# Two layers of grouped-query cross-attention with residual and layer norm

A Trainium2 kernel in raw Bass, and a series of changes to it. Each change is traced through the code, then its result is given.

The kernel runs 32 units (two layers of 16 batch blocks) through a software pipeline in which phase t computes scores of unit t, transposed scores of unit t-2, and the value product, output projection and normalisation of units t-2 to t-5. Queries, keys and row maxima are split into three bf16 parts, mostly on gpsimd; queries and keys pass through `q_scratch` and `k_scratch` in DRAM and return stacked into `q_stack` and `k_stack`. The tensor engine projects queries two units ahead and keys and values as `K_PLAN` and `V_PLAN` say, the scalar engine takes the exponentials and reads projections out of PSUM, and the vector engine takes row maxima, normalises and writes the values into `v_ones`. The sync queue issues nearly all DMAs. Counted semaphores, with program order inside each queue, order the five queues and the reuse of rings and PSUM banks.

## The inputs

The reference program's inputs, by name, type and shape:

~~~text
x: float32 [16, 128, 256]
ctx_2048: float32 [16, 128, 256]
mask_Bx1xSxS2_ff0: float32 [16, 1, 128, 128]
L0_xattn_Wq: float32 [256, 256]
L0_xattn_bq: float32 [256]
L0_xattn_Wk: float32 [256, 64]
L0_xattn_bk: float32 [64]
L0_xattn_Wv: float32 [256, 64]
L0_xattn_bv: float32 [64]
L0_xattn_Wo: float32 [256, 256]
L0_xattn_bo: float32 [256]
L0_xattn_gamma: float32 [256]
L0_xattn_beta: float32 [256]
L1_xattn_Wq: float32 [256, 256]
L1_xattn_bq: float32 [256]
L1_xattn_Wk: float32 [256, 64]
L1_xattn_bk: float32 [64]
L1_xattn_Wv: float32 [256, 64]
L1_xattn_bv: float32 [64]
L1_xattn_Wo: float32 [256, 256]
L1_xattn_bo: float32 [256]
L1_xattn_gamma: float32 [256]
L1_xattn_beta: float32 [256]
~~~

## The kernel

This version passes the check below.

~~~python
from contextlib import ExitStack
import concourse.bass as bass
import numpy as np
from concourse import mybir
F32 = mybir.dt.float32
BF16 = mybir.dt.bfloat16
I32 = mybir.dt.int32
ALU = mybir.AluOpType
ACT = mybir.ActivationFunctionType
AX = mybir.AxisListType
P = 128
LAYERS, BATCH, L, S, D = 2, 16, 128, 128, 256
HEADS, KV, HD = 32, 8, 8
GROUP = HEADS // KV
KT = D // P
UNITS = LAYERS * BATCH
PARTS = 3
TERM_ROWS = PARTS * HD * PARTS
MAX_ROW = TERM_ROWS
STACK_ROWS = MAX_ROW + PARTS
RING, KEY_RING, PARTS_RING = 4, 3, 8
STORES = 4
STRIPS, PAIR = 4, 2
STRIP = 32
V_COLS = PAIR * (STRIPS * STRIP + HD)
KVD = KV * HD
SCALE = float(HD) ** -0.5
EPS = 1e-6
TWO_ONES = float(np.array([0x3F803F80], np.uint32).view(np.float32)[0])
CONTEXT_LOADS = (((0, 1), None), ((1, 2), None), ((2, 5), None), ((5, 8), 0), ((8, 11), 1), ((11, 16), 3))
X_T_LOADS = (((0, 1), None), ((1, 2), None), ((2, 4), None), ((4, 8), 1), ((8, 12), 4), ((12, 16), 7))
X_LOADS = (((0, 2), 1), ((2, 5), 2), ((5, 8), 4), ((8, 12), 6), ((12, 16), 9))
ROWS_PHASE, W_O_PHASE, LATER_W_PHASE = 0, 2, 10
K_SLOT, V_SLOT = 3, 5
KV_PLAN = {0: ((2, 2, 2), (3, 4, 4), (4, 6, 6)), 1: ((5, 2, 2), (6, 4, 4), (7, 6, 6)),
           2: ((8, 2, 2), (9, 4, 4), (10, 6, 6))}
K_PLAN = {(t, slot): b for t, plan in KV_PLAN.items() for b, slot, _ in plan}
V_PLAN = {(t, slot): b for t, plan in KV_PLAN.items() for b, _, slot in plan}
for n, late in enumerate(range(11, BATCH)):
    K_PLAN[4 + 2 * n, K_SLOT] = late
    V_PLAN[5 + 2 * n, V_SLOT] = late
O_BANK_PHASES = 2
CLEARED = (0, 4, 8, 12, 16)
CLEAR_STEPS = 1 + LAYERS * PAIR
LAST_PHASE = UNITS + 4
def live(u):
    return 0 <= u < UNITS
def first_layer(u):
    return 0 <= u < BATCH
def need(engine, sem, count):
    if count > 0:
        engine.wait_ge(sem, count)
def group_of(loads, b):
    return next(n for n, ((low, high), _) in enumerate(loads) if low <= b < high)
def q_reads(u):
    return max(4 * u - 2, 0)
def projected(plan, t, slot):
    return 2 + sum((at, s) < (t, slot) for at, s in plan)
def cross_attention(nc, x, x_t, c_t, mask, w_q, w_kv, w_o, b_q, b_k, b_v, rows, out):
    with ExitStack() as ctx:
        def sb(name, shape, dt):
            return ctx.enter_context(nc.sbuf_tensor(name, shape, dt))
        def sem(name):
            return ctx.enter_context(nc.semaphore(name))
        q_scratch = nc.dram_tensor("q_scratch", (UNITS, PARTS, P, KT * L), BF16).ap()
        k_scratch = nc.dram_tensor("k_scratch", (BATCH, PARTS, LAYERS, HD, KV * S), BF16).ap()
        x_sb = sb("x_sb", [P, BATCH, D], F32)
        xT_sb = sb("xT_sb", [P, BATCH, KT, L], F32)
        cT_sb = sb("cT_sb", [P, BATCH, KT, S], F32)
        mask_sb = sb("mask_sb", [P, BATCH, S], F32)
        wq_sb = sb("wq_sb", [P, LAYERS, KT, D], F32)
        wkv_sb = sb("wkv_sb", [P, KT, 2, LAYERS * KVD], F32)
        wo_sb = sb("wo_sb", [P, LAYERS, KT, D], F32)
        bq_sb = sb("bq_sb", [P, LAYERS, KT], F32)
        bq_scaled = sb("bq_scaled", [P, LAYERS, KT], F32)
        bk_sb = sb("bk_sb", [LAYERS * KVD, 1], F32)
        bv_sb = sb("bv_sb", [P, LAYERS, KVD], F32)
        rows_sb = sb("rows_sb", [P, LAYERS, 3, D], F32)
        identf = sb("identf", [P, P], F32)
        qT = sb("qT", [P, 2, KT * L], F32)
        kT = sb("kT", [P, KEY_RING, S], F32)
        q_rest = sb("q_rest", [P, KT * L], F32)
        k_rest = sb("k_rest", [P, S], F32)
        head_q_rest = sb("head_q_rest", [P, L], F32)
        head_k_rest = sb("head_k_rest", [P, S], F32)
        q_parts = sb("q_parts", [P, 2, PARTS, KT * L], BF16)
        k_parts = sb("k_parts", [P, PARTS_RING, PARTS, S], BF16)
        q_stack = sb("q_stack", [P, RING, HEADS, L], BF16)
        k_stack = sb("k_stack", [P, RING, KV, S], BF16)
        row_max = sb("row_max", [P, 2, HEADS], F32)
        max_neg = sb("max_neg", [PARTS * HEADS, L], F32)
        max_rest = sb("max_rest", [HEADS, L], F32)
        max_parts = sb("max_parts", [PARTS * HEADS, 2, L], BF16)
        v_ones = sb("v_ones", [P, LAYERS, BATCH, V_COLS], F32)
        probs = sb("probs", [P, 2, KV, GROUP * L], F32)
        oT_sb = sb("oT_sb", [P, GROUP * L], F32)
        recip = sb("recip", [P, 16, PAIR], F32)
        attn = sb("attn", [P, D], F32)
        attnT = sb("attnT", [P, KT, L], F32)
        x_bo = sb("x_bo", [P, 2, D], F32)
        z = sb("z", [P, D], F32)
        stats = sb("stats", [P, 6], F32)
        mean_var = sb("mean_var", [P, 2], F32)
        var_eps = sb("var_eps", [P, 1], F32)
        minus_half = sb("minus_half", [P, 1], F32)
        rstd = sb("rstd", [P, 1], F32)
        normed = sb("normed", [P, D], F32)
        scaled = sb("scaled", [P, D], F32)
        mask_top = sb("mask_top", [P, 2], F32)
        mask_any = sb("mask_any", [P, 2], F32)
        mask_most = sb("mask_most", [P, 1], F32)
        no_mask_flag = sb("no_mask_flag", [P, 1], I32)
        def bank(name):
            return ctx.enter_context(nc.psum_tensor(name, [P, 512], F32))
        s_bank = [bank("s_bank0"), bank("s_bank1")]
        t_bank = [bank("t_bank0"), bank("t_bank1")]
        oT_bank = bank("oT_bank")
        o_bank = bank("o_bank")
        qk_bank = bank("qk_bank")
        misc_bank = bank("misc_bank")
        weights_loaded = sem("weights_loaded")
        kv_weights_loaded = sem("kv_weights_loaded")
        biases_loaded = sem("biases_loaded")
        bv_loaded = sem("bv_loaded")
        rows_loaded = sem("rows_loaded")
        wo_loaded = sem("wo_loaded")
        later_weights_loaded = sem("later_weights_loaded")
        context_loaded = [sem(f"context_loaded{n}") for n in range(len(CONTEXT_LOADS))]
        x_t_loaded = [sem(f"x_t_loaded{n}") for n in range(len(X_T_LOADS))]
        x_loaded = [sem(f"x_loaded{n}") for n in range(len(X_LOADS))]
        mask_loaded = [sem("mask_loaded0"), sem("mask_loaded1")]
        ident_step = sem("ident_step")
        k_padded = sem("k_padded")
        v_padded = sem("v_padded")
        v_padded_later = sem("v_padded_later")
        bias_scaled = sem("bias_scaled")
        mask_step = sem("mask_step")
        mask_reduced = sem("mask_reduced")
        flag_ready = sem("flag_ready")
        q_projected = sem("q_projected")
        k_projected = sem("k_projected")
        v_projected = sem("v_projected")
        q_read = sem("q_read")
        k_read = sem("k_read")
        v_ready = sem("v_ready")
        head_q_split = sem("head_q_split")
        head_k_split = sem("head_k_split")
        q_split = sem("q_split")
        k_split = sem("k_split")
        q_stored = [sem("q_stored0"), sem("q_stored1")]
        k_stored = [sem(f"k_stored{n}") for n in range(STORES)]
        q_loaded = sem("q_loaded")
        k_loaded = sem("k_loaded")
        scores_ready = sem("scores_ready")
        max_done = sem("max_done")
        maxT_ready = sem("maxT_ready")
        max_negated = sem("max_negated")
        max_split = sem("max_split")
        max_loaded = sem("max_loaded")
        scoresT_ready = sem("scoresT_ready")
        exp_done = sem("exp_done")
        oT_ready = sem("oT_ready")
        oT_copied = sem("oT_copied")
        o_ready = sem("o_ready")
        recip_done = sem("recip_done")
        o_normed = sem("o_normed")
        attnT_ready = sem("attnT_ready")
        attnT_copied = sem("attnT_copied")
        proj_ready = sem("proj_ready")
        x_bo_ready = sem("x_bo_ready")
        norm_step = sem("norm_step")
        rstd_step = sem("rstd_step")
        affine_step = sem("affine_step")
        yT_ready = sem("yT_ready")
        yT_copied = sem("yT_copied")
        y_left = sem("y_left")
        NORM_STEPS = 4
        SPLIT_STEPS = 3
        MAX_STEPS = 4
        def wait_k_split(engine, b):
            if b == 0:
                engine.wait_ge(head_k_split, SPLIT_STEPS)
            else:
                engine.wait_ge(k_split, SPLIT_STEPS * b)
        block = ctx.enter_context(nc.Block())
        @block.sync
        def _(sp):
            def load_context(n):
                (low, high), _ = CONTEXT_LOADS[n]
                sp.dma_start(cT_sb[:, low:high], c_t.rearrange("p (b k) l -> p b k l", b=BATCH)[:, low:high]
                             ).then_inc(context_loaded[n], 16)
            def load_x_t(n):
                (low, high), _ = X_T_LOADS[n]
                sp.dma_start(xT_sb[:, low:high], x_t.rearrange("p (b k) l -> p b k l", b=BATCH)[:, low:high]
                             ).then_inc(x_t_loaded[n], 16)
            def load_x(n):
                (low, high), _ = X_LOADS[n]
                sp.dma_start(x_sb[:, low:high], x[low:high].rearrange("b l d -> l b d")).then_inc(x_loaded[n], 16)
            def store_q(u):
                if u == 0:
                    sp.wait_ge(head_q_split, 2 + SPLIT_STEPS)
                sp.wait_ge(q_split, SPLIT_STEPS * (u + 1))
                sp.dma_start(q_scratch[u].rearrange("a p n -> p a n"), q_parts[:, u % 2]).then_inc(q_stored[u % 2], 16)
            def store_k(b):
                wait_k_split(sp, b)
                need(sp, k_stored[b % STORES], 16 * (b // STORES))
                sp.dma_start(k_scratch[b].rearrange("c a d (h s) -> (a d h) c s", h=KV), k_parts[:, b % PARTS_RING]
                             ).then_inc(k_stored[b % STORES], 16)
            def load_q(u):
                need(sp, scoresT_ready, KV * (u - RING + 1))
                sp.wait_ge(q_stored[u % 2], 16 * (u // 2 + 1))
                need(sp, q_loaded, 16 * u)
                sp.dma_start(q_stack[0:TERM_ROWS, u % RING].rearrange("p h l -> p (h l)"),
                             q_scratch[u].rearrange("a (d h) n -> (a d) (h n)", d=HD).unsqueeze(1)
                             .broadcast_to([PARTS * HD, PARTS, HEADS * L])).then_inc(q_loaded, 16)
            def load_k(u):
                b, layer = u % BATCH, u // BATCH
                if layer == 0:
                    sp.wait_ge(k_stored[b % STORES], 16 * (b // STORES + 1))
                if u == 0:
                    sp.wait_ge(k_padded, 1)
                need(sp, k_loaded, 16 * PARTS * u)
                for part in range(PARTS):
                    sp.dma_start(k_stack[part * HD * PARTS:(part + 1) * HD * PARTS, u % RING].rearrange("p h s -> p (h s)"),
                                 k_scratch[b, :, layer].rearrange("c d n -> d c n")).then_inc(k_loaded, 16)
            def load_max(u):
                sp.wait_ge(max_split, MAX_STEPS * (u + 1))
                need(sp, max_loaded, 16 * u)
                sp.dma_start(q_stack[MAX_ROW:STACK_ROWS, u % RING],
                             max_parts[:, u % 2].rearrange("p (o l) -> p o l", o=1)).then_inc(max_loaded, 16)
            def head():
                sp.dma_start(wq_sb[:, 0], w_q[0].rearrange("(k p) n -> p k n", p=P)).then_inc(weights_loaded, 16)
                load_x_t(0)
                sp.dma_start(wkv_sb[:].rearrange("p k a n -> p k (a n)"),
                             w_kv.rearrange("(k p) n -> p k n", p=P)).then_inc(kv_weights_loaded, 16)
                load_context(0)
                load_x_t(1)
                load_context(1)
                sp.dma_start(bv_sb[:].rearrange("p a n -> p (a n)"), b_v.partition_broadcast(P)).then_inc(bv_loaded, 16)
                store_q(0)
                store_k(0)
                load_q(0)
                load_k(0)
                load_context(2)
                load_x_t(2)
                store_q(1)
                store_k(1)
            def phase(t):
                if live(t + 1):
                    load_q(t + 1)
                    load_k(t + 1)
                u = t - 5
                if live(u) and not first_layer(u):
                    sp.wait_ge(affine_step, 2 * (u + 1))
                    sp.dma_start(out[u - BATCH], x_sb[:, u - BATCH]).then_inc(y_left, 16)
                if live(t - 1):
                    load_max(t - 1)
                for n, (_, at) in enumerate(CONTEXT_LOADS):
                    if at == t:
                        load_context(n)
                for n, (_, at) in enumerate(X_T_LOADS):
                    if at == t:
                        load_x_t(n)
                if t == ROWS_PHASE:
                    sp.dma_start(rows_sb[:].rearrange("p a r n -> p (a r n)"),
                                 rows.partition_broadcast(P)).then_inc(rows_loaded, 16)
                for n, (_, at) in enumerate(X_LOADS):
                    if at == t:
                        load_x(n)
                if t == W_O_PHASE:
                    sp.dma_start(wo_sb[:, 0], w_o[0].rearrange("(k p) n -> p k n", p=P)).then_inc(wo_loaded, 16)
                if t == LATER_W_PHASE:
                    sp.dma_start(wq_sb[:, 1], w_q[1].rearrange("(k p) n -> p k n", p=P)).then_inc(later_weights_loaded, 16)
                    sp.dma_start(wo_sb[:, 1], w_o[1].rearrange("(k p) n -> p k n", p=P)).then_inc(later_weights_loaded, 16)
                if live(t + 2):
                    store_q(t + 2)
                for slot in range(KV):
                    if (t, slot) in K_PLAN:
                        store_k(K_PLAN[t, slot])
            head()
            for t in range(LAST_PHASE + 1):
                phase(t)
            sp.wait_ge(y_left, 16 * BATCH)
            for n in range(STORES):
                sp.wait_ge(k_stored[n], 16 * BATCH // STORES)
            for n in range(2):
                sp.wait_ge(q_stored[n], 16 * UNITS // 2)
        @block.gpsimd
        def _(pool):
            def split(f, rest, parts, step, done):
                need(pool, step, done)
                nc.gpsimd.tensor_tensor(rest, f, parts[0], ALU.subtract).then_inc(step, 1)
                nc.gpsimd.tensor_tensor(parts[1], f, parts[0], ALU.subtract).then_inc(step, 1)
                pool.wait_ge(step, done + 2)
                nc.gpsimd.tensor_tensor(parts[2], rest, parts[1], ALU.subtract).then_inc(step, 1)
            def split_q(u):
                pool.wait_ge(q_read, q_reads(u + 1))
                n = L if u == 0 else KT * L
                split(qT[:, u % 2, 0:n], q_rest[:, 0:n], [q_parts[:, u % 2, a, 0:n] for a in range(PARTS)],
                      q_split, SPLIT_STEPS * u)
            def split_k(b):
                pool.wait_ge(k_read, 2 * (b + 1))
                split(kT[:, b % KEY_RING], k_rest[:], [k_parts[:, b % PARTS_RING, a] for a in range(PARTS)],
                      k_split, SPLIT_STEPS * (b - 1))
            def split_max(u):
                parts, done = max_parts[:, u % 2], MAX_STEPS * u
                pool.wait_ge(max_negated, u + 1)
                need(pool, max_loaded, 16 * (u - 1))
                nc.gpsimd.tensor_copy(parts, max_neg[:]).then_inc(max_split, 1)
                pool.wait_ge(max_split, done + 1)
                nc.gpsimd.tensor_tensor(max_rest[:], max_neg[0:HEADS], parts[0:HEADS], ALU.subtract).then_inc(max_split, 1)
                pool.wait_ge(max_split, done + 2)
                nc.gpsimd.tensor_tensor(parts[0:2 * HEADS], max_neg[0:2 * HEADS], parts[0:2 * HEADS], ALU.subtract
                                        ).then_inc(max_split, 1)
                pool.wait_ge(max_split, done + 3)
                nc.gpsimd.tensor_tensor(parts[0:HEADS], max_rest[:], parts[0:HEADS], ALU.subtract).then_inc(max_split, 1)
            def add_bias(u):
                layer, b = u // BATCH, u % BATCH
                if u == 0:
                    pool.wait_ge(rows_loaded, 16)
                if layer == 0:
                    pool.wait_ge(x_loaded[group_of(X_LOADS, b)], 16)
                else:
                    pool.wait_ge(affine_step, 2 * (b + 1))
                need(pool, norm_step, NORM_STEPS * (u - 2) + 1)
                nc.gpsimd.tensor_tensor(x_bo[:, u % 2], x_sb[:, b], rows_sb[:, layer, 0], ALU.add).then_inc(x_bo_ready, 1)
            def inverse_deviation(u):
                pool.wait_ge(norm_step, NORM_STEPS * u + 3)
                nc.gpsimd.tensor_scalar(var_eps[:], mean_var[:, 1:2], EPS, None, ALU.add).then_inc(rstd_step, 1)
                pool.wait_ge(rstd_step, 2 * u + 1)
                nc.gpsimd.tensor_tensor(rstd[:], var_eps[:], minus_half[:], ALU.pow).then_inc(rstd_step, 1)
            def affine(u):
                layer, b = u // BATCH, u % BATCH
                pool.wait_ge(norm_step, NORM_STEPS * (u + 1))
                nc.gpsimd.tensor_tensor(scaled[:], normed[:], rows_sb[:, layer, 1], ALU.mult).then_inc(affine_step, 1)
                pool.wait_ge(affine_step, 2 * u + 1)
                pool.wait_ge(x_bo_ready, u + 1)
                nc.gpsimd.tensor_tensor(x_sb[:, b], scaled[:], rows_sb[:, layer, 2], ALU.add).then_inc(affine_step, 1)
            def clear_values(n):
                low, high = CLEARED[n + 1:n + 3]
                nc.gpsimd.memset(v_ones[:, :, low:high], 0.0).then_inc(v_padded_later, 1)
                pool.wait_ge(v_padded_later, n * CLEAR_STEPS + 1)
                for layer in range(LAYERS):
                    for a in range(PAIR):
                        first = a * STRIPS * STRIP + PAIR * HD + a
                        nc.gpsimd.memset(v_ones[:, layer, low:high, first:first + 3 * STRIP + 1:STRIP], 1.0
                                         ).then_inc(v_padded_later, 1)
            def head():
                nc.gpsimd.memset(identf[:], 0.0).then_inc(ident_step, 1)
                nc.gpsimd.memset(minus_half[:], -0.5)
                pool.wait_ge(ident_step, 1)
                nc.gpsimd.affine_select(out=identf[:], in_=identf[:], compare_op=ALU.not_equal, fill=1.0, base=0,
                                        pattern=[[-1, P]], channel_multiplier=1).then_inc(ident_step, 1)
                clear_values(0)
                clear_values(1)
                split_q(0)
                pool.wait_ge(mask_step, 2)
                nc.gpsimd.partition_all_reduce(mask_any[:], mask_top[:], P, bass.bass_isa.ReduceOp.max
                                               ).then_inc(mask_reduced, 1)
                split_q(1)
                split_k(1)
                clear_values(2)
            def phase(t):
                if live(t - 5):
                    affine(t - 5)
                if live(t - 1):
                    split_max(t - 1)
                if live(t - 4):
                    inverse_deviation(t - 4)
                if live(t - 3):
                    add_bias(t - 3)
                if live(t + 2):
                    split_q(t + 2)
                for slot in range(KV):
                    if (t, slot) in K_PLAN:
                        split_k(K_PLAN[t, slot])
            head()
            for t in range(LAST_PHASE + 1):
                phase(t)
        @block.scalar
        def _(act):
            def exp(u, kv):
                act.wait_ge(scoresT_ready, KV * u + kv + 1)
                if kv == 0:
                    need(act, oT_ready, u - 1)
                nc.scalar.activation(probs[:, u % 2, kv], t_bank[kv % 2][:], ACT.Exp).then_inc(exp_done, 1)
            def read_q(u, k, bank):
                layer = u // BATCH
                act.wait_ge(q_projected, 1 if u == 0 else 2 * (u + 1))
                if k == 0 and u >= 2:
                    act.wait_ge(q_split, SPLIT_STEPS * (u - 1))
                    act.wait_ge(q_stored[u % 2], 16 * (u // 2))
                    if u == 2:
                        act.wait_ge(head_q_split, 2 + SPLIT_STEPS)
                for q in (qT[:, u % 2, k * L:(k + 1) * L], q_parts[:, u % 2, 0, k * L:(k + 1) * L]):
                    nc.scalar.activation(q, bank[:, k * L:(k + 1) * L], ACT.Identity,
                                         bias=bq_scaled[:, layer, k:k + 1], scale=SCALE).then_inc(q_read, 1)
            def read_k(b, source):
                act.wait_ge(k_projected, b + 1)
                if b >= KEY_RING:
                    wait_k_split(act, b - KEY_RING)
                if b >= PARTS_RING:
                    act.wait_ge(k_stored[b % STORES], 16 * ((b - PARTS_RING) // STORES + 1))
                for k in (kT[:, b % KEY_RING], k_parts[:, b % PARTS_RING, 0]):
                    nc.scalar.activation(k, source[:, 0:S], ACT.Identity, bias=bk_sb[:, 0:1]).then_inc(k_read, 1)
            def copy_oT(u):
                act.wait_ge(oT_ready, u + 1)
                need(act, o_ready, u)
                nc.scalar.activation(oT_sb[:], oT_bank[:], ACT.Copy).then_inc(oT_copied, 1)
            def copy_attnT(u):
                act.wait_ge(attnT_ready, u + 1)
                need(act, proj_ready, u)
                nc.scalar.activation(attnT[:], o_bank[:, 0:D].rearrange("p (k l) -> p k l", k=KT),
                                     ACT.Copy).then_inc(attnT_copied, 1)
            def copy_yT(u):
                act.wait_ge(yT_ready, u + 1)
                nc.scalar.activation(xT_sb[:, u], qk_bank[:, 0:D].rearrange("p (k l) -> p k l", k=KT),
                                     ACT.Copy).then_inc(yT_copied, 1)
            def head():
                act.dma_start(bq_sb[:], b_q).then_inc(biases_loaded, 16)
                act.dma_start(bk_sb[:], b_k).then_inc(biases_loaded, 16)
                act.wait_ge(biases_loaded, 32)
                nc.scalar.activation(bq_scaled[:], bq_sb[:], ACT.Copy, scale=SCALE).then_inc(bias_scaled, 1)
                for n in range(2):
                    low, high = n * BATCH // 2, (n + 1) * BATCH // 2
                    act.dma_start(mask_sb[:, low:high], mask[low:high].rearrange("b o l s -> l (b o) s")
                                  ).then_inc(mask_loaded[n], 16)
                act.wait_ge(bias_scaled, 1)
                read_q(0, 0, t_bank[0])
                read_k(0, qk_bank)
                read_q(1, 0, o_bank)
                read_q(1, 1, o_bank)
                read_k(1, oT_bank)
            def phase(t):
                def slot(kv):
                    if live(t - 2):
                        exp(t - 2, kv)
                    if kv == 1 and first_layer(t - 6):
                        copy_yT(t - 6)
                    if kv == 2 and live(t - 3):
                        copy_oT(t - 3)
                    if kv in (4, 5) and live(t + 2):
                        read_q(t + 2, kv - 4, qk_bank)
                    if kv == 6 and live(t - 3):
                        copy_attnT(t - 3)
                    if t <= O_BANK_PHASES:
                        if (t, kv) in K_PLAN:
                            read_k(K_PLAN[t, kv], o_bank)
                    elif kv == KV - 1 and (t, K_SLOT) in K_PLAN:
                        read_k(K_PLAN[t, K_SLOT], misc_bank)
                for kv in range(KV):
                    slot(kv)
            head()
            for t in range(LAST_PHASE + 1):
                phase(t)
        @block.vector
        def _(dve):
            def maximum(u, kv):
                dve.wait_ge(scores_ready, KV * u + kv + 1)
                if kv == 0:
                    need(dve, maxT_ready, u - 1)
                nc.vector.tensor_reduce(row_max[:, u % 2, GROUP * kv:GROUP * (kv + 1)],
                                        s_bank[kv % 2][:].rearrange("p (g s) -> p g s", g=GROUP),
                                        AX.X, ALU.max).then_inc(max_done, 1)
            def negate_max(u):
                dve.wait_ge(maxT_ready, u + 1)
                need(dve, max_split, MAX_STEPS * u)
                nc.vector.tensor_scalar(max_neg[:], misc_bank[0:PARTS * HEADS, 0:L], -1.0, None,
                                        ALU.mult).then_inc(max_negated, 1)
            def normalise(u):
                o = o_bank[:].rearrange("p (n c) -> p n c", c=STRIP)
                dve.wait_ge(o_ready, u + 1)
                nc.vector.reciprocal(recip[:], o[:, :, PAIR * HD:PAIR * (HD + 1)]).then_inc(recip_done, 1)
                dve.wait_ge(recip_done, u + 1)
                need(dve, attnT_ready, u)
                nc.vector.tensor_tensor(attn[:].rearrange("p (n a d) -> p n a d", a=PAIR, d=HD),
                                        o[:, :, 0:PAIR * HD].rearrange("p n (a d) -> p n a d", a=PAIR),
                                        recip[:].unsqueeze(3).broadcast_to([P, 16, PAIR, HD]),
                                        ALU.mult).then_inc(o_normed, 1)
            def add_input(u):
                dve.wait_ge(proj_ready, u + 1)
                dve.wait_ge(x_bo_ready, u + 1)
                need(dve, norm_step, NORM_STEPS * u)
                nc.vector.tensor_tensor(z[:], o_bank[:, 0:D], x_bo[:, u % 2], ALU.add).then_inc(norm_step, 1)
            def moments(u):
                done = NORM_STEPS * u
                dve.wait_ge(norm_step, done + 1)
                nc.vector.bn_stats(stats[:], z[:]).then_inc(norm_step, 1)
                dve.wait_ge(norm_step, done + 2)
                nc.vector.bn_aggr(mean_var[:], stats[:]).then_inc(norm_step, 1)
            def standardise(u):
                dve.wait_ge(rstd_step, 2 * (u + 1))
                need(dve, affine_step, 2 * u - 1)
                nc.vector.tensor_scalar(normed[:], z[:], mean_var[:, 0:1], rstd[:, 0:1],
                                        ALU.subtract, ALU.mult).then_inc(norm_step, 1)
            def values(b, source):
                dve.wait_ge(v_projected, b + 1)
                for n in range(3):
                    if b == CLEARED[n + 1]:
                        dve.wait_ge(v_padded_later, (n + 1) * CLEAR_STEPS)
                for layer in range(LAYERS):
                    to = v_ones[:, layer, b].rearrange("p (a x) -> p a x", a=PAIR)[:, :, 0:STRIPS * STRIP]
                    nc.vector.tensor_tensor(
                        to.rearrange("p a (j c) -> p a j c", c=STRIP)[:, :, :, 0:HD],
                        source[:, layer * KVD:(layer + 1) * KVD].rearrange("p (a j d) -> p a j d", a=PAIR, d=HD),
                        bv_sb[:, layer].rearrange("p (a j d) -> p a j d", a=PAIR, d=HD),
                        ALU.add).then_inc(v_ready, 1)
            def clear_values():
                nc.vector.memset(v_ones[:, :, CLEARED[0]:CLEARED[1]], 0.0).then_inc(v_padded, 1)
                dve.wait_ge(v_padded, 1)
                for layer in range(LAYERS):
                    for a in range(PAIR):
                        first = a * STRIPS * STRIP + PAIR * HD + a
                        nc.vector.memset(v_ones[:, layer, CLEARED[0]:CLEARED[1], first:first + 3 * STRIP + 1:STRIP], 1.0
                                         ).then_inc(v_padded, 1)
            def head_query():
                q = qT[:, 0, L:2 * L]
                parts = [q_parts[:, 0, a, L:2 * L] for a in range(PARTS)]
                dve.wait_ge(bias_scaled, 1)
                dve.wait_ge(q_projected, 2)
                nc.vector.tensor_scalar(q, t_bank[1][:, L:2 * L], SCALE, bq_scaled[:, 0, 1:2],
                                        ALU.mult, ALU.add).then_inc(head_q_split, 1)
                dve.wait_ge(head_q_split, 1)
                nc.vector.tensor_copy(parts[0], q).then_inc(head_q_split, 1)
                dve.wait_ge(head_q_split, 2)
                nc.vector.tensor_tensor(head_q_rest[:], q, parts[0], ALU.subtract).then_inc(head_q_split, 1)
                nc.vector.tensor_tensor(parts[1], q, parts[0], ALU.subtract).then_inc(head_q_split, 1)
                dve.wait_ge(head_q_split, 4)
                nc.vector.tensor_tensor(parts[2], head_q_rest[:], parts[1], ALU.subtract).then_inc(head_q_split, 1)
            def head_key():
                parts = [k_parts[:, 0, a] for a in range(PARTS)]
                dve.wait_ge(k_read, 2)
                nc.vector.tensor_tensor(head_k_rest[:], kT[:, 0], parts[0], ALU.subtract).then_inc(head_k_split, 1)
                nc.vector.tensor_tensor(parts[1], kT[:, 0], parts[0], ALU.subtract).then_inc(head_k_split, 1)
                dve.wait_ge(head_k_split, 2)
                nc.vector.tensor_tensor(parts[2], head_k_rest[:], parts[1], ALU.subtract).then_inc(head_k_split, 1)
            def head():
                nc.vector.memset(k_stack[64:96].rearrange("p r h l -> p (r h l)").bitcast(F32), TWO_ONES
                                 ).then_inc(k_padded, 1)
                clear_values()
                head_query()
                head_key()
                dve.wait_ge(bv_loaded, 16)
                dve.wait_ge(v_padded, CLEAR_STEPS)
                values(0, misc_bank)
                for n in range(2):
                    dve.wait_ge(mask_loaded[n], 16)
                    nc.vector.tensor_reduce(mask_top[:, n:n + 1], mask_sb[:, n * BATCH // 2:(n + 1) * BATCH // 2],
                                            AX.XY, ALU.max, apply_absolute_value=True).then_inc(mask_step, 1)
                values(1, s_bank[1])
                dve.wait_ge(mask_reduced, 1)
                nc.vector.tensor_tensor(mask_most[:], mask_any[:, 0:1], mask_any[:, 1:2], ALU.max).then_inc(mask_step, 1)
                dve.wait_ge(mask_step, 3)
                nc.vector.tensor_scalar(no_mask_flag[:], mask_most[:], 0.0, None, ALU.is_equal).then_inc(flag_ready, 1)
            def phase(t):
                def slot(kv):
                    if kv == 5 and live(t - 3):
                        normalise(t - 3)
                    if live(t):
                        maximum(t, kv)
                    if kv == 1 and live(t - 1):
                        negate_max(t - 1)
                    if kv == 1 and live(t - 4):
                        add_input(t - 4)
                    if kv == 2 and live(t - 4):
                        moments(t - 4)
                    if kv == 6 and live(t - 4):
                        standardise(t - 4)
                    if (t, kv - 1) in V_PLAN:
                        values(V_PLAN[t, kv - 1], misc_bank)
                for kv in range(KV):
                    slot(kv)
            head()
            for t in range(LAST_PHASE + 1):
                phase(t)
        @block.tensor
        def _(pe):
            def scores(u, kv, masked):
                n, r = KV * u + kv, u % RING
                if kv == 0:
                    pe.wait_ge(q_loaded, 16 * (u + 1))
                    pe.wait_ge(k_loaded, 16 * PARTS * (u + 1))
                if n == 1:
                    pe.wait_ge(v_ready, 2 * LAYERS)
                need(pe, max_done, n - 1)
                for g in range(GROUP):
                    mm = nc.tensor.matmul(s_bank[kv % 2][:, g * S:(g + 1) * S],
                                          q_stack[0:TERM_ROWS, r, GROUP * kv + g], k_stack[0:TERM_ROWS, r, kv],
                                          start=(g == 0), stop=(g == GROUP - 1 and not masked), skip_group_check=True)
                if masked:
                    mm = nc.tensor.matmul(s_bank[kv % 2][:].rearrange("p (g s) -> p g s", g=GROUP), identf[:],
                                          mask_sb[:, u % BATCH].unsqueeze(1).broadcast_to([P, GROUP, S]),
                                          start=False, stop=True, skip_group_check=True)
                mm.then_inc(scores_ready, 1)
            def scoresT(u, kv, masked):
                n, r = KV * u + kv, u % RING
                if kv == 0:
                    pe.wait_ge(max_loaded, 16 * (u + 1))
                need(pe, exp_done, n - 1)
                mm = nc.tensor.matmul(t_bank[kv % 2][:], k_stack[0:STACK_ROWS, r, kv],
                                      q_stack[0:STACK_ROWS, r, GROUP * kv:GROUP * (kv + 1)],
                                      start=True, stop=not masked)
                if masked:
                    mm = nc.tensor.matmul(t_bank[kv % 2][:].rearrange("p (g l) -> p g l", g=GROUP),
                                          mask_sb[:, u % BATCH], identf[:].unsqueeze(1).broadcast_to([P, GROUP, L]),
                                          start=False, stop=True)
                mm.then_inc(scoresT_ready, 1)
            def query(u, n, bank, first):
                layer, b = u // BATCH, u % BATCH
                for k in range(KT):
                    mm = nc.tensor.matmul(bank[:, n * L:(n + 1) * L], wq_sb[:, layer, k, n * P:(n + 1) * P],
                                          xT_sb[:, b, k], start=(first and k == 0), stop=(k == KT - 1),
                                          skip_group_check=True)
                mm.then_inc(q_projected, 1)
            def key(b, bank):
                for k in range(KT):
                    mm = nc.tensor.matmul(bank[:, 0:S], wkv_sb[:, k, 0], cT_sb[:, b, k],
                                          start=(k == 0), stop=(k == KT - 1))
                mm.then_inc(k_projected, 1)
            def value(b, bank):
                for k in range(KT):
                    mm = nc.tensor.matmul(bank[:, 0:LAYERS * KVD], cT_sb[:, b, k], wkv_sb[:, k, 1],
                                          start=(k == 0), stop=(k == KT - 1))
                mm.then_inc(v_projected, 1)
            def project_q(u, n):
                layer, b = u // BATCH, u % BATCH
                if n == 0:
                    if u > 2:
                        pe.wait_ge(q_read, q_reads(u))
                    need(pe, yT_copied, min(u - 7, BATCH))
                    if u == BATCH:
                        pe.wait_ge(later_weights_loaded, 32)
                    if layer == 0:
                        pe.wait_ge(x_t_loaded[group_of(X_T_LOADS, b)], 16)
                    else:
                        pe.wait_ge(yT_copied, b + 1)
                    if u == 2:
                        pe.wait_ge(k_read, 2)
                query(u, n, qk_bank, n == 0)
            def project_k(b, t):
                pe.wait_ge(context_loaded[group_of(CONTEXT_LOADS, b)], 16)
                pe.wait_ge(k_read, 2 * b)
                if t <= O_BANK_PHASES:
                    pe.wait_ge(q_read, q_reads(2))
                    key(b, o_bank)
                else:
                    pe.wait_ge(max_negated, t)
                    pe.wait_ge(v_ready, LAYERS * projected(V_PLAN, t, K_SLOT))
                    key(b, misc_bank)
            def project_v(b, t, slot):
                need(pe, max_negated, t)
                if t > O_BANK_PHASES:
                    pe.wait_ge(k_read, 2 * projected(K_PLAN, t, slot))
                pe.wait_ge(v_ready, LAYERS * b)
                value(b, misc_bank)
            def transpose_max(u):
                pe.wait_ge(max_done, KV * (u + 1))
                need(pe, max_negated, u)
                pe.wait_ge(k_read, 2 * projected(K_PLAN, u + 1, 0))
                pe.wait_ge(v_ready, LAYERS * projected(V_PLAN, u + 1, 0))
                for a in range(PARTS):
                    mm = nc.tensor.matmul(misc_bank[a * HEADS:(a + 1) * HEADS, 0:L], row_max[:, u % 2], identf[:],
                                          start=True, stop=True)
                mm.then_inc(maxT_ready, 1)
            def probs_v(u, a):
                pe.wait_ge(exp_done, KV * u + STRIPS * (a + 1))
                if a == 0:
                    need(pe, oT_copied, u)
                    if u == 0:
                        pe.wait_ge(k_read, 4)
                    if first_layer(u):
                        pe.wait_ge(v_ready, LAYERS * (u + 1))
                for j in range(STRIPS):
                    kv = a * STRIPS + j
                    mm = nc.tensor.matmul(oT_bank[STRIP * j:STRIP * (j + 1)],
                                          v_ones[:, u // BATCH, u % BATCH, kv * STRIP:(kv + 1) * STRIP],
                                          probs[:, u % 2, kv], start=(a == 0), stop=(a == PAIR - 1))
                if a == PAIR - 1:
                    mm.then_inc(oT_ready, 1)
            def transpose_o(u):
                pe.wait_ge(oT_copied, u + 1)
                need(pe, norm_step, NORM_STEPS * (u - 1) + 1)
                pe.wait_ge(k_read, 2 * projected(K_PLAN, O_BANK_PHASES + 1, 0))
                for g in range(GROUP):
                    mm = nc.tensor.transpose(o_bank[:, g * P:(g + 1) * P], oT_sb[:, g * L:(g + 1) * L], identf[:])
                mm.then_inc(o_ready, 1)
            def transpose_attn(u):
                pe.wait_ge(o_normed, u + 1)
                for k in range(KT):
                    mm = nc.tensor.transpose(o_bank[:, k * L:(k + 1) * L], attn[:, k * P:(k + 1) * P], identf[:])
                mm.then_inc(attnT_ready, 1)
            def project_out(u):
                pe.wait_ge(attnT_copied, u + 1)
                if u == 0:
                    pe.wait_ge(wo_loaded, 16)
                for k in range(KT):
                    mm = nc.tensor.matmul(o_bank[:, 0:D], attnT[:, k], wo_sb[:, u // BATCH, k],
                                          start=(k == 0), stop=(k == KT - 1))
                mm.then_inc(proj_ready, 1)
            def transpose_y(u):
                pe.wait_ge(affine_step, 2 * (u + 1))
                pe.wait_ge(q_read, q_reads(u + 8))
                for k in range(KT):
                    mm = nc.tensor.transpose(qk_bank[:, k * L:(k + 1) * L], x_sb[:, u, k * P:(k + 1) * P], identf[:])
                mm.then_inc(yT_ready, 1)
            def head():
                pe.wait_ge(weights_loaded, 16)
                pe.wait_ge(x_t_loaded[0], 16)
                for n in range(KT):
                    query(0, n, t_bank[n], True)
                pe.wait_ge(kv_weights_loaded, 16)
                pe.wait_ge(context_loaded[0], 16)
                key(0, qk_bank)
                value(0, misc_bank)
                pe.wait_ge(x_t_loaded[1], 16)
                for n in range(KT):
                    query(1, n, o_bank, n == 0)
                pe.wait_ge(context_loaded[1], 16)
                key(1, oT_bank)
                value(1, s_bank[1])
            def phase(t, masked):
                def slot(kv):
                    if live(t):
                        scores(t, kv, masked)
                    if live(t - 2):
                        scoresT(t - 2, kv, masked)
                    if (t, kv) in K_PLAN:
                        project_k(K_PLAN[t, kv], t)
                    if (t, kv) in V_PLAN:
                        project_v(V_PLAN[t, kv], t, kv)
                slot(0)
                if first_layer(t - 6):
                    transpose_y(t - 6)
                if live(t - 4):
                    project_out(t - 4)
                slot(1)
                if live(t - 1):
                    transpose_max(t - 1)
                if live(t - 3):
                    probs_v(t - 3, 1)
                slot(2)
                if live(t + 2):
                    project_q(t + 2, 0)
                slot(3)
                if live(t + 2):
                    project_q(t + 2, 1)
                slot(4)
                if live(t - 3):
                    transpose_o(t - 3)
                slot(5)
                slot(6)
                if live(t - 2):
                    probs_v(t - 2, 0)
                if live(t - 3):
                    transpose_attn(t - 3)
                slot(7)
            head()
            pe.wait_ge(ident_step, 2)
            pe.wait_ge(flag_ready, 1)
            no_mask = pe.value_load(no_mask_flag[0:1, 0:1])
            with pe.If(no_mask):
                for t in range(LAST_PHASE + 1):
                    phase(t, False)
            with pe.Else():
                for t in range(LAST_PHASE + 1):
                    phase(t, True)
def kernel(**inputs):
    import concourse.bacc as bacc
    from concourse.bass_utils import run_bass_kernel_spmd
    def both(name):
        return [np.asarray(inputs[f"L{n}_xattn_{name}"]) for n in range(LAYERS)]
    q_order = np.arange(D).reshape(HEADS // 2, 2, HD).transpose(1, 2, 0).reshape(-1)
    k_order = np.arange(KVD).reshape(KV, HD).T.reshape(-1)
    o_order = np.arange(D).reshape(PAIR, STRIPS, GROUP, HD).transpose(2, 1, 0, 3).reshape(-1)
    x, context = np.asarray(inputs["x"]), np.asarray(inputs["ctx_2048"])
    def features_first(a):
        return a.reshape(BATCH, L, KT, P).transpose(3, 0, 2, 1).reshape(P, BATCH * KT, L)
    arrays = {
        "x": x,
        "x_t": features_first(x),
        "c_t": features_first(context),
        "mask": np.asarray(inputs["mask_Bx1xSxS2_ff0"]),
        "w_q": np.stack([w[:, q_order] for w in both("Wq")]),
        "w_kv": np.concatenate([w[:, k_order] for w in both("Wk")] + both("Wv"), axis=1),
        "w_o": np.stack([w[o_order] for w in both("Wo")]),
        "b_q": np.stack([b[q_order].reshape(KT, P) for b in both("bq")]).transpose(2, 0, 1),
        "b_k": np.concatenate([b[k_order] for b in both("bk")])[:, None],
        "b_v": np.concatenate(both("bv")),
        "rows": np.stack([np.concatenate(r) for r in zip(both("bo"), both("gamma"), both("beta"))]).reshape(-1),
    }
    nc = bacc.Bacc("TRN2", target_bir_lowering=False, num_devices=1)
    arrays = {name: np.ascontiguousarray(a) for name, a in arrays.items()}
    args = [nc.dram_tensor(name, a.shape, mybir.dt.from_np(a.dtype), kind="ExternalInput").ap()
            for name, a in arrays.items()]
    result = nc.dram_tensor("result", (BATCH, L, D), F32, kind="ExternalOutput").ap()
    cross_attention(nc, *args, result)
    done = run_bass_kernel_spmd(nc, [arrays], core_ids=[0])
    return done.results[0]["result"]
~~~

## The check

Each version is built for the chip and then run in the instruction-level simulator with its race detector on. The run must end, and the outputs must be finite and agree with the reference within bounds. A version can fail by a data race (a PSUM bank conflict among them), a semaphore race, a deadlock, NaN or inf, wrong values, a read of memory that it has not written, or a refusal by the build. The simulator fills memory that was never written with NaN and refuses most reads of bytes that still belong to an earlier tile.

## Change 1, to the kernel above

~~~diff
--- before.py
+++ after.py
@@ -400,7 +400,7 @@
                 if b >= KEY_RING:
                     wait_k_split(act, b - KEY_RING)
                 if b >= PARTS_RING:
-                    act.wait_ge(k_stored[b % STORES], 16 * ((b - PARTS_RING) // STORES + 1))
+                    act.wait_ge(k_stored[b % 2], 16 * ((b - PARTS_RING) // 2 + 1))
                 for k in (kT[:, b % KEY_RING], k_parts[:, b % PARTS_RING, 0]):
                     nc.scalar.activation(k, source[:, 0:S], ACT.Identity, bias=bk_sb[:, 0:1]).then_inc(k_read, 1)
             def copy_oT(u):
@@ -435,8 +435,8 @@
                 def slot(kv):
                     if live(t - 2):
                         exp(t - 2, kv)
-                    if kv == 1 and first_layer(t - 6):
-                        copy_yT(t - 6)
+                    if kv == 1 and first_layer(t - 5):
+                        copy_yT(t - 5)
                     if kv == 2 and live(t - 3):
                         copy_oT(t - 3)
                     if kv in (4, 5) and live(t + 2):
@@ -627,7 +627,7 @@
                 if n == 0:
                     if u > 2:
                         pe.wait_ge(q_read, q_reads(u))
-                    need(pe, yT_copied, min(u - 7, BATCH))
+                    need(pe, yT_copied, min(u - 6, BATCH))
                     if u == BATCH:
                         pe.wait_ge(later_weights_loaded, 32)
                     if layer == 0:
@@ -699,7 +699,7 @@
                 mm.then_inc(proj_ready, 1)
             def transpose_y(u):
                 pe.wait_ge(affine_step, 2 * (u + 1))
-                pe.wait_ge(q_read, q_reads(u + 8))
+                pe.wait_ge(q_read, q_reads(u + 7))
                 for k in range(KT):
                     mm = nc.tensor.transpose(qk_bank[:, k * L:(k + 1) * L], x_sb[:, u, k * P:(k + 1) * P], identf[:])
                 mm.then_inc(yT_ready, 1)
@@ -729,8 +729,8 @@
                     if (t, kv) in V_PLAN:
                         project_v(V_PLAN[t, kv], t, kv)
                 slot(0)
-                if first_layer(t - 6):
-                    transpose_y(t - 6)
+                if first_layer(t - 5):
+                    transpose_y(t - 5)
                 if live(t - 4):
                     project_out(t - 4)
                 slot(1)
~~~

The change indexes the `k_stored` wait in `read_k` by `b % 2` with new counts, and runs `transpose_y` and `copy_yT` one phase earlier. Two things are to be checked: whether every `read_k(b)` from block 8 on is ordered after the store of block `b - PARTS_RING` from `k_parts`, and whether `qk_bank` passes between `read_q`, `transpose_y`, `copy_yT` and `project_q` without overlap.

`store_k(b)` still increments `k_stored[b % STORES]`, one of four. In `read_k`, blocks 8 and 9 therefore wait for the stores of 0 and 1, and blocks 10 to 15 for those of 4, 5, 8, 9, 12 and 13, all planned in earlier phases, so each wait is met. Slot reuse is ordered by another path. `load_k(b - 8)` waits for its own block's store, `scores(b - 8, 0)` waits for that load through `k_loaded`, and PE issues `key(b)` later: `key(10)` follows `scores(2, 0)` in phase 2. `read_k(b)` waits for `k_projected` at b + 1, so the store has finished.

In phase t, `transpose_y(t - 5)` waits for `q_reads(t + 2)` = 2 + 4(t + 1), which is every read up to unit t + 1, the last that `project_q` wrote to `qk_bank`. `copy_yT(t - 5)` waits for `yT_ready` at t - 4. `project_q(t + 2, 0)` waits for `yT_copied` at u - 6 = t - 4, and `read_q` follows `q_projected`. The `affine(t - 5)` that `transpose_y` needs opens Pool phase t and rests on `standardise(t - 5)` of phase t - 1, so no cycle arises.

Verdict: it passes the check.

Result: the version passed the check.

## Change 2, to the kernel above

~~~diff
--- before.py
+++ after.py
@@ -27,7 +27,7 @@
 SCALE = float(HD) ** -0.5
 EPS = 1e-6
 TWO_ONES = float(np.array([0x3F803F80], np.uint32).view(np.float32)[0])
-CONTEXT_LOADS = (((0, 1), None), ((1, 2), None), ((2, 5), None), ((5, 8), 0), ((8, 11), 1), ((11, 16), 3))
+CONTEXT_LOADS = (((0, 1), None), ((1, 2), None), ((2, 5), None), ((5, 8), None), ((8, 11), 0), ((11, 16), 1))
 X_T_LOADS = (((0, 1), None), ((1, 2), None), ((2, 4), None), ((4, 8), 1), ((8, 12), 4), ((12, 16), 7))
 X_LOADS = (((0, 2), 1), ((2, 5), 2), ((5, 8), 4), ((8, 12), 6), ((12, 16), 9))
 ROWS_PHASE, W_O_PHASE, LATER_W_PHASE = 0, 2, 10
@@ -54,6 +54,8 @@
     return next(n for n, ((low, high), _) in enumerate(loads) if low <= b < high)
 def q_reads(u):
     return max(4 * u - 2, 0)
+def keys_of(t):
+    return [K_PLAN[t, slot] for slot in range(KV) if (t, slot) in K_PLAN]
 def projected(plan, t, slot):
     return 2 + sum((at, s) < (t, slot) for at, s in plan)
 def cross_attention(nc, x, x_t, c_t, mask, w_q, w_kv, w_o, b_q, b_k, b_v, rows, out):
@@ -245,19 +247,23 @@
                 load_x_t(2)
                 store_q(1)
                 store_k(1)
+                load_context(3)
             def phase(t):
                 if live(t + 1):
                     load_q(t + 1)
                     load_k(t + 1)
+                for b in keys_of(t - 1):
+                    if b != t + 1:
+                        store_k(b)
+                for n, (_, at) in enumerate(CONTEXT_LOADS):
+                    if at == t:
+                        load_context(n)
                 u = t - 5
                 if live(u) and not first_layer(u):
                     sp.wait_ge(affine_step, 2 * (u + 1))
                     sp.dma_start(out[u - BATCH], x_sb[:, u - BATCH]).then_inc(y_left, 16)
                 if live(t - 1):
                     load_max(t - 1)
-                for n, (_, at) in enumerate(CONTEXT_LOADS):
-                    if at == t:
-                        load_context(n)
                 for n, (_, at) in enumerate(X_T_LOADS):
                     if at == t:
                         load_x_t(n)
@@ -274,9 +280,9 @@
                     sp.dma_start(wo_sb[:, 1], w_o[1].rearrange("(k p) n -> p k n", p=P)).then_inc(later_weights_loaded, 16)
                 if live(t + 2):
                     store_q(t + 2)
-                for slot in range(KV):
-                    if (t, slot) in K_PLAN:
-                        store_k(K_PLAN[t, slot])
+                for b in keys_of(t):
+                    if b == t + 2:
+                        store_k(b)
             head()
             for t in range(LAST_PHASE + 1):
                 phase(t)
~~~

The change brings context loads forward and defers each `store_k` to the next phase, except for the block that `load_k` takes there. Two things are to be checked: whether `keys_of` makes `phase` store every planned block exactly once and ahead of its `load_k`, and whether the `k_split` waits now ahead of `load_max` can be met without that load.

`K_PLAN` holds blocks 2 to 4, 5 to 7 and 8 to 10 in phases 0, 1 and 2, and 11 to 15 singly in phases 4, 6, 8, 10 and 12. A block b planned in phase p passes `b == t + 2` there only if b = p + 2; otherwise it passes `b != t + 1` in phase p + 1. Each is stored once. Block 2 alone takes the first way, ahead of `load_k(2)` in phase 1. Block 3 is stored in phase 1 and loaded in phase 2; block 15 is stored in phase 13 and loaded in phase 14.

In phase t the deferred `k_split` waits concern blocks planned in phase t - 1, and their `project_k`, `read_k` and `split_k` all run in that phase. PE there runs `scoresT(t - 3, ...)`, whose `load_max(t - 3)` was issued in sync phase t - 2. `load_max(t - 1)` serves `scoresT(t - 1, 0)` in phase t + 1, so the waits are met without it.

Context group 3 is issued once, in `head`. Groups 4 and 5 go out in phases 0 and 1, and PE needs them in phases 2 and 4.

Verdict: it passes the check.

Result: the version passed the check.

## Change 3, on top of change 2

~~~diff
--- before.py
+++ after.py
@@ -546,6 +546,8 @@
                 clear_values()
                 head_query()
                 head_key()
+                nc.vector.memset(k_stack[64:96].rearrange("p r h l -> p (r h l)").bitcast(F32), TWO_ONES
+                                 ).then_inc(k_padded, 1)
                 dve.wait_ge(bv_loaded, 16)
                 dve.wait_ge(v_padded, CLEAR_STEPS)
                 values(0, misc_bank)
~~~

The change repeats the vector engine's memset of `k_stack[64:96]` after `head_key`, with a second increment of `k_padded`. Two things are to be checked: whether the `k_padded` wait in `load_k(0)` orders its DMAs after every memset of the rows they write, and whether rows 64 to 71 of `k_stack` hold the loaded key parts when `scores` and `scoresT` read them.

`load_k(0)` waits for `k_padded` at 1, and the memset that opens the vector engine's `head` supplies that 1. The repeated memset raises the semaphore to 2, a count that no line awaits. The other wait in `load_k(0)` is for `k_stored[0]`; `store_k(0)` waits for `head_k_split` at 3, which comes from the last subtract of `head_key`. The repeated memset is the instruction after that subtract, so the sync queue is ordered behind everything before it and not behind it.

The memset writes partitions 64 to 95 of `k_stack` over all four ring slots. With `part` = 2, `load_k(0)` writes rows 48 to 71 of slot 0. Both write rows 64 to 71 with no order between them, which is a data race.

At the second place, `scores(0, 0)` waits for `q_loaded` and `k_loaded`, and neither counts the memset. Rows 64 to 71 should hold key parts for the 72 `TERM_ROWS`. If the memset lands after the DMA they hold ones, and `scores` and `scoresT` of unit 0 multiply ones in place of keys.

Verdict: it fails with a data race.

Result: the version failed with a data race.

~~~text
RaceCondition: Single-core race (core 0)
WRITE(k_stack) without proper synchronization with prior op WRITE(k_stack) which is DVE instruction #15, but this WRITE is only synchronized with DVE instructions through #14. The current op is SDMA packets on HWDGE queue of SP (qSPDynamicHW) engines 0,1,2,3,4,5,6,7 (#12 on engine 0).
Prior Instruction I-2679 : DVE Memset out=[dt.float32@k_stack_set+131072:[[2048, 32], [1, 2048]]] mode=Const constant=1065369472  update:S[k_padded]++1
Current Instruction I-70 :  SP DMACopy out=[dt.bfloat16@k_stack_set+196608:[[4096, 24], [1, 1], [1, 1024]]] in=[dt.bfloat16@k_scratch_set:[[1024, 8], [16384, 3], [1, 1024]]] queue=qSPDynamicHW mode=Copy oob_is_err=True cce_op=AluOpType.bypass single_packet=False ant_dge_precooked=False  update:S[k_loaded]+=16
~~~

## Change 4, on top of change 1

~~~diff
--- before.py
+++ after.py
@@ -19,7 +19,6 @@
 MAX_ROW = TERM_ROWS
 STACK_ROWS = MAX_ROW + PARTS
 RING, KEY_RING, PARTS_RING = 4, 3, 8
-STORES = 4
 STRIPS, PAIR = 4, 2
 STRIP = 32
 V_COLS = PAIR * (STRIPS * STRIP + HD)
@@ -148,7 +147,7 @@
         q_split = sem("q_split")
         k_split = sem("k_split")
         q_stored = [sem("q_stored0"), sem("q_stored1")]
-        k_stored = [sem(f"k_stored{n}") for n in range(STORES)]
+        k_stored = [sem("k_stored0"), sem("k_stored1")]
         q_loaded = sem("q_loaded")
         k_loaded = sem("k_loaded")
         scores_ready = sem("scores_ready")
@@ -203,9 +202,8 @@
                 sp.dma_start(q_scratch[u].rearrange("a p n -> p a n"), q_parts[:, u % 2]).then_inc(q_stored[u % 2], 16)
             def store_k(b):
                 wait_k_split(sp, b)
-                need(sp, k_stored[b % STORES], 16 * (b // STORES))
                 sp.dma_start(k_scratch[b].rearrange("c a d (h s) -> (a d h) c s", h=KV), k_parts[:, b % PARTS_RING]
-                             ).then_inc(k_stored[b % STORES], 16)
+                             ).then_inc(k_stored[b % 2], 16)
             def load_q(u):
                 need(sp, scoresT_ready, KV * (u - RING + 1))
                 sp.wait_ge(q_stored[u % 2], 16 * (u // 2 + 1))
@@ -216,7 +214,7 @@
             def load_k(u):
                 b, layer = u % BATCH, u // BATCH
                 if layer == 0:
-                    sp.wait_ge(k_stored[b % STORES], 16 * (b // STORES + 1))
+                    sp.wait_ge(k_stored[b % 2], 16 * (b // 2 + 1))
                 if u == 0:
                     sp.wait_ge(k_padded, 1)
                 need(sp, k_loaded, 16 * PARTS * u)
@@ -281,10 +279,9 @@
             for t in range(LAST_PHASE + 1):
                 phase(t)
             sp.wait_ge(y_left, 16 * BATCH)
-            for n in range(STORES):
-                sp.wait_ge(k_stored[n], 16 * BATCH // STORES)
             for n in range(2):
                 sp.wait_ge(q_stored[n], 16 * UNITS // 2)
+                sp.wait_ge(k_stored[n], 16 * BATCH // 2)
         @block.gpsimd
         def _(pool):
             def split(f, rest, parts, step, done):
~~~

The change replaces the four `k_stored` semaphores by two, chosen by block parity, and drops the wait in `store_k` on earlier stores. Two things are to be checked: whether a `k_stored` count awaited in `load_k` can be reached only once block `b` itself has landed in `k_scratch`, and whether `read_k` rewrites a `k_parts` slot only after its earlier store has finished.

`store_k(b)` now increments `k_stored[b % 2]` and no longer waits for an earlier store, so several even blocks can be in flight on `k_stored[0]`. The sync queue ends phase 0 with `store_k(2)`, `store_k(3)` and `store_k(4)`. Block 0 has left `k_stored[0]` at 16; block 2 should bring it to 32 and block 4 to 48. In phase 1, `load_k(2)` waits for `16 * (b // 2 + 1)` = 32.

Blocks 2 and 4 supply 32 increments between them, and any 16 satisfy the wait. The Trainium skill, in "DMA: Bandwidth & Descriptors", states that a later DMA's early engine completions can fill the count of an earlier one on the same semaphore. `load_k(2)` may then read `k_scratch[2]` before all of block 2 has landed. This wait can be met by either store, which is a semaphore race.

The second place comes later. `read_k(10, ...)` waits for `k_stored[0]` at 32 before it rewrites slot 2 of `k_parts`. It is met in phase 2, after the failing wait of `load_k(2)` in phase 1.

Verdict: it fails with a semaphore race.

Result: the version failed with a semaphore race.

~~~text
SemaphoreRace: SP (I-99) waits for semaphore $146 k_stored0 >= 32, which can be met by SP (I-90) (incremented it to 32) and also by SP (I-94) (incremented it to 48): on hardware the wait may pass after either.
~~~

## Change 5, on top of change 1

~~~diff
--- before.py
+++ after.py
@@ -27,7 +27,7 @@
 SCALE = float(HD) ** -0.5
 EPS = 1e-6
 TWO_ONES = float(np.array([0x3F803F80], np.uint32).view(np.float32)[0])
-CONTEXT_LOADS = (((0, 1), None), ((1, 2), None), ((2, 5), None), ((5, 8), 0), ((8, 11), 1), ((11, 16), 3))
+CONTEXT_LOADS = (((0, 1), None), ((1, 2), None), ((2, 4), None), ((4, 6), 0), ((6, 8), 1), ((8, 12), 2), ((12, 16), 5))
 X_T_LOADS = (((0, 1), None), ((1, 2), None), ((2, 4), None), ((4, 8), 1), ((8, 12), 4), ((12, 16), 7))
 X_LOADS = (((0, 2), 1), ((2, 5), 2), ((5, 8), 4), ((8, 12), 6), ((12, 16), 9))
 ROWS_PHASE, W_O_PHASE, LATER_W_PHASE = 0, 2, 10
@@ -400,7 +400,7 @@
                 if b >= KEY_RING:
                     wait_k_split(act, b - KEY_RING)
                 if b >= PARTS_RING:
-                    act.wait_ge(k_stored[b % 2], 16 * ((b - PARTS_RING) // 2 + 1))
+                    act.wait_ge(k_stored[b % STORES], 16 * ((b - PARTS_RING) // STORES + 1))
                 for k in (kT[:, b % KEY_RING], k_parts[:, b % PARTS_RING, 0]):
                     nc.scalar.activation(k, source[:, 0:S], ACT.Identity, bias=bk_sb[:, 0:1]).then_inc(k_read, 1)
             def copy_oT(u):
~~~

The change splits the context into seven loads at new phases and returns the `k_stored` wait in `read_k` to indexing by `STORES`. Two things are to be checked: whether each `load_context`, issued after `load_max` in its phase, is reached without waiting on a `project_k` that needs it, and whether the `read_k` wait covers the store of block `b - PARTS_RING`.

The seven groups cover blocks 0 to 15 once; `head` issues groups 0 to 2 and `phase` issues 3 to 6 in phases 0, 1, 2 and 5. In phase 0 group 3 follows only `load_q(1)` and `load_k(1)`, fed by `head`, and PE needs it in slot 6 for block 4. In phase 1 group 4 follows `load_max(0)`, which rests on `transpose_max(0)` after PE's slot 1; that waits for blocks 0 to 4, while block 6 first needs group 4 in slot 4. In phase 2 group 5 follows `load_max(1)`, which rests on `transpose_max(1)` and blocks 0 to 7, ahead of `project_k(8)` in slot 2. Group 6 goes out in phase 5 and block 12 is projected in phase 6.

`read_k` waits for 16 on `k_stored[b % STORES]` for blocks 8 to 11, and for 32 for blocks 12 to 15. `store_k` increments the same index and first awaits `16 * (b // STORES)`, so one store per semaphore is in flight. The 16 stands for blocks 0 to 3 and the 32 for blocks 4 to 7, which is b - `PARTS_RING` each time.

Verdict: it passes the check.

Result: the version passed the check.
